# A change to a kernel

A Trainium2 kernel in raw Bass. Each change is traced through the code before it is run; then its result is given, and at the end why.

## The inputs

From the reference program:

~~~python
kernel_name = 'mk_seq_postln_d1_jaxref_r8_03d467'
~~~

The reference program's inputs, by name, type and shape:

~~~text
L0_attn_x: float32 [1, 2048, 128]
L0_attn_W_in: float32 [784, 128]
L0_attn_dt_W: float32 [16, 16]
L0_attn_dt_b: float32 [16]
L0_attn_A_log: float32 [16]
L0_attn_D_param: float32 [16]
L0_attn_W_out: float32 [128, 128]
L0_attn_norm_w: float32 [128]
L0_ffn_keys: float32 [16, 128]
L0_ffn_w1: float32 [16, 512, 128]
L0_ffn_b1: float32 [16, 512]
L0_ffn_w2: float32 [16, 128, 512]
L0_ffn_b2: float32 [16, 128]
L0_ffn_rw: float32 [16, 128]
L0_ffn_rb: float32 [16]
~~~

## The kernel

This version passes the check below. Parts that the changes do not touch are left out, as marked.

~~~python
from contextlib import ExitStack
import numpy as np
import concourse.bass as bass
from concourse import mybir
ALU = mybir.AluOpType
ACT = mybir.ActivationFunctionType
AX_X = mybir.AxisListType.X
F32 = mybir.dt.float32
BF16 = mybir.dt.bfloat16
I32 = mybir.dt.int32
U32 = mybir.dt.uint32
P = 128
D = 128
S = 2048
NT = S // P
H, HD, NS = 16, 8, 16
Q = 64
NC = P // Q
# ... lines 19 to 26 stand in the diff
NP = NT // 2
NA, NB = 4, 10
NF, NM = S * TOPK // P, E // 2
# ... lines 30 to 41 left out
EPS_LN, EPS_RMS = 1e-5, 1e-6
# ... lines 43 to 69 left out
def run_steps(eng, body, n, unroll, lo, last, top=None, first=0):
    hi = lo + (n - lo) // unroll * unroll
# ... lines 72 to 84 left out
def wait_apart(eng, waits, past, past_value):
    waits = [(sem, v if isinstance(v, int) else eng.to_reg(v)) for sem, v in waits]
    eng.wait_ge(past, past_value)
    for sem, v in waits:
        eng.wait_ge(sem, v)
def const_table():
# ... lines 91 to 110 left out
    at, out, n = {}, [], 0
    for k, v in cols.items():
        at[k] = (n, n + v.shape[1])
        n += v.shape[1]
# ... lines 115 to 121 stand in the diff
        return np.broadcast_to(v[None, :], (P, v.shape[0]))
    same = (p // Q) == (np.arange(P)[None] // Q)
    decay = same * ((p <= np.arange(P)[None]) * 1.0 - 0.5)
# ... lines 125 to 132 stand in the diff
        def sb(name, shape, dt=F32):
            return ctx.enter_context(nc.sbuf_tensor(name, shape, dt))
        def sem(name):
            return ctx.enter_context(nc.semaphore(name))
# ... lines 137 to 143 stand in the diff
        rows_all = sb("rows_all", [P, NT, ROW])
        ones, chunk = sb("ones", [P, P]), sb("chunk", [P, 2, P])
        winT = sb("winT", [D, 768])
        woutT = sb("woutT", [D, D])
        wonat, woutn = sb("wonat", [D, D]), sb("woutn", [D, DE])
        kT = sb("kT", [D, 2, E])
        kw, idkw = sb("kw", [D, E]), sb("idkw", [D, DE])
# ... lines 151 to 157 left out
        def view(*shape):
            n = int(np.prod(shape))
            a = shared[:, used[0]:used[0] + n]
            used[0] += n
            if len(shape) > 1:
# ... lines 163 to 172 stand in the diff
        fBz = sb("fBz", [P, NT, NC, H])
        ts, gs = (sb(n, [P, NT * NC, H]) for n in ("ts", "gs"))
        gm, ghalf = sb("gm", [P, NP, CP + 1, 4]), sb("ghalf", [P, NT * NC * 2, 4])
        gmx = sb("gmx", [P, NP, 4 * HD * (CP + 1)])
        hx = sb("hx", [P, 4 * HD * (CP + 1) + CP * NP])
        before = sb("before", [P, P], BF16)
# ... lines 179 to 181 left out
        def two(name, shape, dt=F32):
            return ring(2, name, shape, dt)
        sc01 = [view(H, Q) for i in range(2)]
        cbd = [view(2, NC, HR * Q) for i in range(2)]
# ... lines 186 to 192 stand in the diff
        yr, yg, yT = (two(n, [P, NC, D]) for n in ("yr", "yg", "yT"))
        ysq = sb("ysq", [P, NC, D])
        ss, lns, rs, lnv, rv, rw, xq, nmr = (two(n, [P, NC]) for n in ("ss", "lns", "rs", "lnv", "rv", "rw", "xq", "nmr"))
        bn, mv = two("bn", [P, NC, 6]), two("mv", [P, NC, 2])
# ... lines 197 to 243 left out
        bank = [psum[k][:, i * 512:(i + 1) * 512] for k in ("0", "1", "2", "34", "5", "67") for i in range(len(k))]
# ... lines 245 to 261 left out
        def c(name):
            return cst[:, at[name][0]:at[name][1]]
# ... lines 264 to 282 stand in the diff
                 "xz_dve ds_dve h_dve sm0_dve sm1_dve ys_dve y_dve yg_dve res_dve mv_dve x2_dve xq_dve kl_dve nm_dve lg_dve "
                 "mx_dve ix_dve gd_dve oh_dve pk_dve pl_dve base_dve ohs_dve sli_dve gr_dve gate_dve "
                 "cb_act bd_act b_act yit_act sq_act lns_act rs_act yt_act lnv_act rv_act x2_act pk_act e_act ge_act")
        s1 = {n: sem(n) for n in names.split()}
        sent, sent2 = sems("sent", TOPK), sems("sent_late", TOPK)
        cnt_mm, c2, tb_mm, tab_done = (sem(n) for n in "cnt_mm c2 tb_mm tab_done".split())
        gm_set, c1, tb0_mm, var_dve, rv_pool, ge_pool = (sem(n) for n in "gm_set c1 tb0_mm var_dve rv_pool ge_pool".split())
        names3 = "bt_mm h_mm yb_mm bt_act w1_dve w2_act ht_act yb_dve yw_act c_id id_dve gt_dve"
        s3 = {n: sem(n) for n in names3.split()}
# ... lines 292 to 294 left out
        sf = {n: sem(n) for n in names4.split()}
        y4in, oout = sems("y4in", NG), sem("oout")
# ... lines 297 to 303 stand in the diff
                stage(t)
        def pair(stage, m_, first=0):
            if first <= m_ < NP:
                stage(m_)
        def expert_of(engine, b):
            return expert_at(engine, b.val())
        def expert_at(engine, k):
            _, regs = nc.values_load_multi_w_load_instructions(
                tbi[0:1, 0, bass.ds(k, 1)], engines=[engine], min_val=0,
                max_val=E - 1, skip_runtime_bounds_check_because="the table holds counts cut to E - 1")
            return regs[0]
        @block.sync
        def _(sp):
# ... lines 317 to 329 stand in the diff
            sp.dma_start(w1s[:, :, 0:F + FB], d["w1T"]).then_inc(ld["w1"], 16)
            sp.dma_start(w1s[:, :, F + FB:WB], d["b2"].partition_broadcast(P).rearrange("p (e f) -> p e f", e=E)
                         ).then_inc(ld["b2"], 16)
            sp.dma_start(w2s[:], d["w2T"]).then_inc(ld["w2"], 16)
            sp.wait_ge(tab_done, 1)
            sp.wait_ge(s1["yi_mm"], NT - 2)
            for k in range(TOPK):
                sp.wait_ge(sent[k], 16 * 2 * EARLY)
            def rows_in(s):
# ... lines 339 to 341 left out
                if b.peeled and b.off == NE:
                    sp.wait_ge(tab_done, 2)
                    for k in range(TOPK):
                        sp.wait_ge(sent2[k], 16 * (NT - 2 * EARLY))
# ... lines 346 to 362 left out
            for g in range(NG):
                sp.wait_ge(sf["o_fin"], g + 1)
                for s in range(2):
                    sp.dma_start(d["out"].rearrange("(g s q i) d -> g s i q d", g=NG, s=2, q=NC)[g, s],
                                 o4[g][s * Q:(s + 1) * Q, :, :]).then_inc(oout, 16)
            sp.wait_ge(oout, 16 * 2 * NG)
        @block.tensor
        def _(pe):
            mm = pe.matmul
# ... lines 372 to 421 stand in the diff
                mm(bank[5][:, 32:32 + E], wonat[:, :], idkw[:, D:DE], start=True, stop=True).then_inc(ksq_mm, 1)
            def project(t):
# ... lines 424 to 429 stand in the diff
                    m = pe.transpose(bank[0][:, (j + 1) * P:(j + 2) * P], cb[t % 4][:, 2 + j, :], ident)
                m.then_inc(s1["pj_mm"], 1)
            def project_cb(t):
                after(s1["cb_act"], t)
                after(s1["bd_act"], t)
                pe.wait_ge(ld["win"], 16)
                pe.wait_ge(ld[f"xT{t // 4}"], 16)
                for k, c0 in enumerate((384, 512, 128, 256)):
                    m = mm(bank[2][:, k * P:(k + 1) * P], winT[:, c0:c0 + P], xT_all[:, t * P:(t + 1) * P],
                           start=True, stop=True)
                m.then_inc(s1["cbt_mm"], 1)
            def scores(t):
                after(s1["sm0_dve"], t)
                after(s1["sm1_dve"], t)
# ... lines 444 to 449 stand in the diff
                        for r, b in enumerate(score_banks):
                            rows = slice(r * HR * NS, (r + 1) * HR * NS)
                            m = mm(bank[b][q * Q:(q + 1) * Q, j * P:(j + 1) * P], c_[rows, 2 + j, q * Q:(q + 1) * Q],
# ... lines 453 to 473 stand in the diff
                for j in range(2):
                    for q in range(NC):
                        for s in range(2):
                            m = mm(bank[5][s * Q:(s + 1) * Q, q * D + j * 64:q * D + (j + 1) * 64],
# ... lines 478 to 480 left out
            def y_intra(t):
# ... lines 482 to 489 left out
                for a in (0, 2, 1, 3):
                    if a < 2:
                        pe.wait_ge(s1[f"sm{a}_dve"], t + 1)
# ... lines 493 to 497 left out
            def y_back(m_):
                pick = ident.rearrange("p (c z q w) -> p q c z w", c=4, z=2, q=NC)[:, :, :, 0, :]
                pe.wait_ge(s1["yit_act"], 2 * m_ + 2)
                for a in range(4):
                    for s in range(2):
                        y = bank[5][s * Q:(s + 1) * Q, 0:NC * D].rearrange("p (q a c w) -> p q a c w", q=NC, a=4, c=4)
                        m = mm(y[:, :, a, :, :], yiT[s][:, a * Q:(a + 1) * Q], pick, start=False, stop=(a == 3),
                               skip_group_check=True)
                m.then_inc(s1["y_mm"], 1)
            def skip_products(m_):
                if m_ == 0:
                    pe.wait_ge(wxd_done, 1)
                    pe.wait_ge(wo_done0, 2)
                for q in range(NC):
                    mm(bank[5][:, 256 + q * D:256 + (q + 1) * D], xTp[:, 2 * m_ + q, :], wxd[:, :], start=False, stop=True,
# ... lines 513 to 519 stand in the diff
                for q in range(NC):
                    m = pe.transpose(late[:, q * D:(q + 1) * D], yg[m_ % 2][:, q, :], ident)
                m.then_inc(s1["yt_mm"], 1)
            def out_product(m_):
                if m_ == 0:
                    pe.wait_ge(wo_done0, 2)
                    pe.wait_ge(ld["idn"], 16)
# ... lines 527 to 551 left out
            pe.wait_ge(ld["dtlow"], 16)
            mm(bank[5][:, 0:H], dtlow[:, 0:D], dtlow[:, D:D + H], start=True, stop=True).then_inc(wc_mm, 1)
# ... lines 554 to 577 stand in the diff
                mm(early_tab.rearrange("p (k b) -> p k b", k=2), ones[:, :], dg[:, 0:2, 0:NE], start=True, stop=True
                   ).then_inc(tb0_mm, 1)
# ... lines 580 to 621 left out
            def expert_out(b):
                u = b.slot(2)
                if b.mixed():
# ... lines 625 to 628 left out
                    for f in range(FB):
                        for h in range(2):
                            m = mm(out_bank(u)[h * HB:(h + 1) * HB, :], hT[u][:, f * P + h * HB:f * P + (h + 1) * HB],
                                   w2d[u][:, f, :] if h else w2s[:, bass.ds(ex, 1), f, :], start=(f == 0), stop=(f == FB - 1),
                                   skip_group_check=True)
# ... lines 634 to 706 left out
        def _(ve):
            tt, ts_, stt = ve.tensor_tensor, ve.tensor_scalar, ve.scalar_tensor_tensor
            def after(done, n):
                if n > 0:
                    ve.wait_ge(done, n)
            def by_head(a):
                return a.rearrange("p (h w) -> p h w", h=H)
            def skip_weights(_):
                ve.wait_ge(ld["win"], 16)
                tt(wxd[:].rearrange("p (h w) -> p h w", h=H), winT[:, 0:D].rearrange("p (h w) -> p h w", h=H),
                   sm("D_param").unsqueeze(2).broadcast_to([P, H, HD]), ALU.mult).then_inc(wxd_done, 1)
# ... lines 718 to 726 stand in the diff
            def router_bias(_):
                ve.wait_ge(ksq_mm, 2)
                tt(kb[:], sm("rb"), bank[5][:, 16:16 + E], ALU.subtract).then_inc(kb_done, 1)
            def out_weights(_):
                ve.wait_ge(ld["wout"], 16)
                ts_(woutn[:, 0:D], woutT[:], sm("norm_w"), None, ALU.mult).then_inc(wo_done0, 1)
            def out_keys(_):
                ve.wait_ge(ksq_mm, 2)
                ts_(woutn[:, D:DE], bank[5][:, 32:32 + E], sm("norm_w"), None, ALU.mult).then_inc(wo_done0, 1)
            def row_constants(_):
                ve.wait_ge(ld["cst"], 16)
# ... lines 738 to 768 stand in the diff
                m.then_inc(ts_dve, 1)
                k0, k1 = max(lo * NC - 1, 0), hi * NC - 1
                ve.wait_ge(ts_dve, g + 1)
# ... lines 772 to 778 stand in the diff
                m.then_inc(fB_dve, 1)
            def take_x(t):
                ve.wait_ge(fB_dve, 1 + (t >= NA) + (t >= NB))
                ve.wait_ge(s1["pj_mm"], t + 1)
                after(s1["yi_mm"], t - 3)
                tt(xz[t % 4][:].rearrange("p (h q w) -> p q h w", h=H, q=NC),
                   by_head(bank[0][:, 0:D]).unsqueeze(1).broadcast_to([P, NC, H, HD]),
                   fBz[:, t, :, :].unsqueeze(3).broadcast_to([P, NC, H, HD]), ALU.mult).then_inc(s1["xz_dve"], 1)
            def new_states(m_):
                ve.wait_ge(s1["st_mm"], 2 * m_ + 2)
                ve.wait_ge(gm_pool, 1 + (m_ >= 1) + (m_ >= NP // 2))
# ... lines 790 to 797 left out
            def causal(t, r):
# ... lines 799 to 801 left out
                tt(sc[t % 4][:, r * HH:(r + 1) * HH, :].rearrange("p (b h) i -> p b h i", b=2),
                   two_banks.rearrange("p b (h i) -> p b h i", h=H // 4),
                   sm("causal").unsqueeze(1).unsqueeze(1).broadcast_to([P, 2, H // 4, Q]), ALU.mult).then_inc(s1[f"sm{r}_dve"], 1)
            def causal0(t):
                causal(t, 0)
# ... lines 807 to 813 stand in the diff
                   bank[5][:, 0:NC * D].rearrange("p (q h w) -> p q h w", q=NC, h=H),
                   fC[:, :, m_, :].unsqueeze(3).broadcast_to([P, NC, H, HD]), ALU.mult).then_inc(s1["ys_dve"], 1)
            def y_add(m_):
# ... lines 817 to 829 stand in the diff
                for q in range(NC):
                    m = ve.bn_stats(bn[m_ % 2][:, q, :], out_rows(q))
# ... lines 832 to 849 left out
            def square_sums(m_):
                root_of_var(m_)
                if m_ == NP - 1:
                    tt(rw[m_ % 2][:], rv[m_ % 2][:], rv[m_ % 2][:], ALU.mult).then_inc(rw_dve, 1)
# ... lines 854 to 894 left out
            def next_base(m_):
                now = c("ebase") if m_ == 0 else base[m_ % 2][:]
                tt(base[(m_ + 1) % 2][:], late[:, 320:320 + E], now, ALU.add).then_inc(s1["base_dve"], 1)
            def place(m_):
# ... lines 899 to 901 left out
                tt(pos[m_ % 2][:], late[:, 288:288 + NC * E].rearrange("p (q e) -> p q e", q=NC),
                   now.unsqueeze(1).broadcast_to([P, NC, E]), ALU.add).then_inc(s1["pl_dve"], 1)
# ... lines 904 to 911 left out
            def gates(m_):
# ... lines 913 to 918 left out
                ve.reciprocal(gr[m_ % 2][:], gsum[m_ % 2][:]).then_inc(s1["gr_dve"], 1)
                ve.wait_ge(s1["gr_dve"], m_ + 1)
# ... lines 921 to 964 stand in the diff
            def early_shift():
                ve.wait_ge(c1, 1)
                ts_(nbi[:, 0, :], cnti[:], 7, None, ALU.arith_shift_right).then_inc(c1, 1)
# ... lines 968 to 970 left out
            def early_scan():
                ve.wait_ge(c1, 3)
                ve.tensor_tensor_scan(cum[:], ones[:, 0:E], nbf[:, 0, :], 0.0, ALU.mult, ALU.add).then_inc(c1, 1)
            def early_cut():
                ve.wait_ge(c1, 4)
                ts_(fulls[:, 1:E + 1], cum[:], float(NE), None, ALU.min).then_inc(c1, 1)
            def early_place():
                ve.wait_ge(c1, 5)
                ts_(cmp_[:], fulls[:, 1:E + 1], c("part"), None, ALU.is_le).then_inc(c1, 1)
                tt(ae[:], fulls[:, 1:E + 1], fulls[:, 0:E], ALU.subtract).then_inc(c1, 1)
            def early_expert():
                ve.wait_ge(c1, 6)
                ve.tensor_reduce(ev[:], cmp_[:], AX_X, ALU.add).then_inc(c1, 1)
                tt(cnb[:], cmp_[:], fulls[:, 1:E + 1], ALU.mult).then_inc(c1, 1)
# ... lines 985 to 991 left out
            def early_row():
                ve.wait_ge(c1, 11)
                stt(out=lo_[:], in0=ev[:], scalar=float(S), in1=t2[:], op0=ALU.mult, op1=ALU.add).then_inc(c1, 1)
            def early_diag():
# ... lines 996 to 998 left out
                ts_(dg[:, 1, 0:NE], ident[:, 0:NE], lo_[:, 0:1], None, ALU.mult).then_inc(c1, 1)
# ... lines 1000 to 1003 left out
            def last_var():
                ve.wait_ge(s1["mv_dve"], NP)
                ve.wait_ge(s1["rv_act"], NP - 1)
                ts_(lnv[(NP - 1) % 2][:], mv[(NP - 1) % 2][:, :, 1], sm("eps")[:, 1:2], None, ALU.add).then_inc(var_dve, 1)
            for s in range(1, NP):
# ... lines 1009 to 1015 left out
                pair(gates, s - 3)
                if s == EARLY + 2:
                    early_shift()
                tile(causal0, 2 * s - 1)
                pair(carry, s - 1, first=1)
                if s == EARLY + 2:
                    early_float()
                pair(res_stats, s - 2)
                if s == EARLY + 2:
                    early_scan()
                pair(res_moments, s - 2)
# ... lines 1027 to 1031 left out
                if s == EARLY + 2:
                    early_cut()
                pair(logits, s - 2)
                tile(causal1, 2 * s)
                tile(causal0, 2 * s)
                pair(best, s - 2)
# ... lines 1038 to 1043 stand in the diff
                    early_expert()
                pair(best_ids, s - 2)
                if s == EARLY + 2:
# ... lines 1047 to 1184 left out
            def out_bias(b):
# ... lines 1186 to 1195 left out
                tt(yb[u][:], out_bank(u), w1c[b.slot(RB)][:, F + FB:WB], ALU.add).then_inc(s3["yb_dve"], 1)
            def step3(s):
                for fn, lag in ((ids, 0), (take_w1, -1), (row_ids, 2), (out_bias, 2)):
                    if s.back(lag).live(NBLK):
                        fn(s.back(lag))
            def moe(b):
                step3(Step(0, 4, b, True))
            new_states(7)
            carry(7)
            causal1(15)
            causal0(15)
            place(5)
            gated(6)
# ... lines 1209 to 1213 left out
            ve.wait_ge(ld["w1"], 16)
            ve.wait_ge(ld["b2"], 16)
            ve.wait_ge(s1["yi_mm"], NT - 2)
# ... lines 1217 to 1292 left out
            def sums(g):
                ve.wait_ge(y4in[g], 16)
                tt(s4[g], y4[g][:, :, 0:D], y4[g][:, :, D:2 * D], ALU.add).then_inc(sf["c_fin"], 1)
# ... lines 1296 to 1315 left out
        def _(ac):
            act, cp = ac.activation, ACT.Copy
# ... lines 1318 to 1348 stand in the diff
                ac.wait_ge(s1["h_dve"], m_ + 1)
                after(s1["yc_mm"], m_ - 1)
# ... lines 1351 to 1355 left out
            def cb_copy(t):
                after(s1["yc_mm"], (t - 2) // 2)
                after(s1["sc_mm"], t - 3)
                ac.wait_ge(s1["cbt_mm"], t + 1)
                act(cb[t % 4].rearrange("p k t -> p (k t)"), bank[2][:, :], cp).then_inc(s1["cb_act"], 1)
            def block_diag(t):
                ac.wait_ge(s1["cbt_mm"], t + 1)
                after(s1["sc_mm"], t - 1)
                for h in range(HR):
                    m = act(cbd[t % 2][:, :, :, h * Q:(h + 1) * Q],
                            bank[2][:, 0:2 * P].rearrange("p (j q i) -> p j q i", j=2, q=NC), cp, scale=sm("head2")[:, h:h + 1])
# ... lines 1367 to 1374 stand in the diff
                act(yiT[t % 2][:], turned_y, cp).then_inc(s1["yit_act"], 1)
            def square(m_):
# ... lines 1377 to 1382 left out
            def log_ms(m_):
                ac.wait_ge(s1["sq_act"], m_ + 1)
                after(s1["rs_act"], m_ - 1)
                act(lns[m_ % 2][:], ss[m_ % 2][:], ACT.Ln, scale=1.0 / D, bias=sm("eps")[:, 0:1]).then_inc(s1["lns_act"], 1)
            def inv_rms(m_):
                ac.wait_ge(s1["lns_act"], m_ + 1)
                after(s1["yg_dve"], m_ - 1)
                act(rs[m_ % 2][:], lns[m_ % 2][:], ACT.Exp, scale=-0.5).then_inc(s1["rs_act"], 1)
            def yT_copy(m_):
                ac.wait_ge(s1["yt_mm"], m_ + 1)
                after(s1["wo_mm"], m_ - 1)
                act(yT[m_ % 2][:].rearrange("p q d -> p (q d)"), late[:, 0:NC * D], cp).then_inc(s1["yt_act"], 1)
            def log_var(m_):
                ac.wait_ge(s1["mv_dve"], m_ + 1)
                after(s1["rv_act"], m_ - 1)
                act(lnv[m_ % 2][:], mv[m_ % 2][:, :, 1], ACT.Ln, bias=sm("eps")[:, 1:2]).then_inc(s1["lnv_act"], 1)
            def inv_dev(m_):
# ... lines 1400 to 1403 left out
                act(rw[m_ % 2][:], lnv[m_ % 2][:], ACT.Exp, scale=-1.0).then_inc(s1["rv_act"], 1)
            def rows_normed(m_):
                ac.wait_ge(s1["nm_dve"], m_ + 1)
                ac.wait_ge(s1["lg_dve"], m_ + 1)
                for q in range(NC):
                    m = act(rows_all[:, 2 * m_ + q, 0:D], out_rows(q), ACT.Identity, scale=rv[m_ % 2][:, q:q + 1],
                            bias=nmr[m_ % 2][:, q:q + 1])
                m.then_inc(s1["x2_act"], 1)
            def ids_packed(m_):
                ac.wait_ge(s1["ix_dve"], m_ + 1)
                act(rows_all[:, 2 * m_:2 * m_ + 2, RA:RI], i8[m_ % 2][:, :, 0:TOPK], cp).then_inc(s1["pk_act"], 1)
            def gate_exp(m_):
                ac.wait_ge(s1["gd_dve"], m_ + 1)
                after(s1["gate_dve"], m_ - 1)
# ... lines 1418 to 1454 stand in the diff
                tile(yiT_copy, 2 * s - 1)
                pair(rows_normed, s - 2)
# ... lines 1457 to 1460 left out
                if s < NP - 1:
                    pair(square, s - 1, first=0)
                tile(cb_copy, 2 * s + 2, first=4)
                if s < NP - 1:
# ... lines 1465 to 1470 stand in the diff
                if s < NP - 1:
                    tile(yiT_copy, 2 * s, first=2)
                tile(take_b, 2 * s + 2, first=4)
                tile(cb_copy, 2 * s + 3, first=5)
                if s < NP - 1:
                    pair(states_out, s, first=1)
# ... lines 1477 to 1480 left out
            def bt_copy(b):
# ... lines 1482 to 1484 left out
                act(xbT[b.slot(2)][:], turned_rows(), cp).then_inc(s3["bt_act"], 1)
            def gelu(b):
# ... lines 1487 to 1497 left out
                for f in range(FB):
                    m = act(hT[u][:, f * P:(f + 1) * P], hidden_bank(u)[:, f * P:(f + 1) * P], ACT.Gelu,
                            bias=w[:, F + f:F + f + 1])
# ... lines 1501 to 1554 left out
            def shifted(g):
                ac.wait_ge(sf["sh_fin"], g + 1)
                for t in range(GT):
                    at_t = g * GT + t
                    m = act(o4[g][:, t, :], bank[g][:, t * D:(t + 1) * D], ACT.Identity, scale=rv4[:, at_t:at_t + 1],
                            bias=sh4[:, at_t:at_t + 1])
# ... lines 1561 to 1568 left out
        def _(po):
# ... lines 1570 to 1621 left out
                po.tensor_tensor(of_chunks, of_chunks, sm("head16").unsqueeze(1).broadcast_to([P, k1 - k0, H]),
                                 ALU.mult).then_inc(gm_set, 1)
# ... lines 1624 to 1671 left out
def kernel(**inputs):
# ... lines 1673 to 1678 left out
    win = a["L0_attn_W_in"]
# ... lines 1680 to 1702 left out
~~~

## The check

Each version is built for the chip and then run in the instruction-level simulator with its race detector on. The run must end, and the outputs must be finite and agree with the reference within bounds. A version can fail by a data race, a semaphore race, a deadlock, NaN or inf, wrong values, a read of memory that it has not written, or a refusal by the build. The simulator fills memory that was never written with NaN and refuses most reads of bytes that still belong to an earlier tile.

## Change 1, to the kernel above

~~~diff
--- before.py
+++ after.py
@@ -19,8 +19,7 @@
 HH = H // 2
 CP = 2 * NC
 HR = H // 8
-ZG = 4
-NZ = -(-NT // ZG)
+XG = 4
 DE = D + 16
 E, TOPK, F = 16, 4, 512
 FB = F // P
@@ -115,7 +114,7 @@
         out.append(v.astype(np.float32))
     return at, np.ascontiguousarray(np.concatenate(out, 1))
 SMALL = {"dt_b": (0, 16), "A_log": (16, 32), "D_param": (32, 48), "rb": (48, 64), "norm_w": (64, 65), "eps": (65, 67),
-         "decay": (67, 195), "causal": (195, 259), "head2": (259, 261), "head16": (261, 277)}
+         "decay": (67, 195), "causal": (195, 259), "head2": (259, 261), "head16": (261, 277), "dt_bT": (277, 278)}
 def small_table(dt_b, a_log, d_param, rb, norm_w):
     p = np.arange(P)[:, None]
     def rep(v):
@@ -125,8 +124,9 @@
     causal = (p % Q <= np.arange(Q)[None]) * 1.0
     head2 = (p % (HR * NS) // NS == np.arange(HR)[None]) * 1.0
     head16 = (p // NS == np.arange(H)[None] % HH) * 1.0
+    dt_bt = np.tile(np.concatenate([dt_b, np.zeros(H)]), 4)[:, None]
     return np.concatenate([rep(dt_b), rep(a_log), rep(d_param), rep(rb), norm_w[:, None],
-                           rep(np.array([EPS_RMS, EPS_LN])), decay, causal, head2, head16], 1).astype(np.float32)
+                           rep(np.array([EPS_RMS, EPS_LN])), decay, causal, head2, head16, dt_bt], 1).astype(np.float32)
 def block_and_moe(nc, d, debug=None):
     at, _ = const_table()
     with ExitStack() as ctx:
@@ -137,7 +137,7 @@
         def sems(name, n):
             return [sem(f"{name}{i}") for i in range(n)]
         cst = sb("cst", [P, at["of_half"][1]])
-        small = sb("small", [P, SMALL["head16"][1]])
+        small = sb("small", [P, SMALL["dt_bT"][1]])
         dtlow = sb("dtlow", [16, D + 16])
         xT_all = sb("xT_all", [D, S])
         xTp = sb("xTp", [D, NT, P])
@@ -163,10 +163,10 @@
                 names = " ".join("abcd"[:len(shape)])
                 a = a.rearrange(f"p ({names}) -> p {names}", **dict(zip("abcd", shape)))
             return a
-        wdt = sb("wdt", [D, H])
+        wdt = sb("wdt", [D, 2 * H])
+        dtT = sb("dtT", [P, XG * P])
         wxd = sb("wxd", [D, D])
-        sil_all = sb("sil_all", [P, NT, D])
-        dtu, dta, dts, dA = (sb(n, [P, NT, H]) for n in ("dtu", "dta", "dts", "dA"))
+        dta, dts, dA = (sb(n, [P, NT, H]) for n in ("dta", "dts", "dA"))
         expA = sb("expA", [P, H])
         fC = sb("fC", [P, NC, NP, H])
         fE = sb("fE", [P, NT, H])
@@ -186,7 +186,9 @@
         used[0] = 4096
         cb = [view(4, P) for i in range(4)]
         sc = sc01 + [view(H, Q) for i in range(2)]
-        bs = two("bs", [P, H * NS])
+        bz = sb("bz", [P, 4, H * NS + D])
+        ez = sb("ez", [P, NC, D])
+        sil = two("sil", [P, NC, D])
         xz = ring(4, "xz", [P, NC * D])
         yiT = two("yiT", [P, NC * D])
         hs = two("hs", [P, CP, 2, D // 2])
@@ -264,19 +266,21 @@
         def sm(name):
             return small[:, SMALL[name][0]:SMALL[name][1]]
         ident = c("ident")
-        Z_BANKS, DT_BANKS = (6, 1, 3, 4), (6, 1)
-        def decay_sums(g):
-            return bank[5][:, P:2 * P] if g == 0 else bank[1][:, 0:2 * (NB - NA) * H]
+        dt_turned = bank[6][:, :].rearrange("p (t h) -> p t h", t=NT)[:, :, 0:H]
+        decay_sums = bank[3][:, 0:2 * NT * H]
         def chunk_totals(g, k):
-            w = (NA, NB - NA, NT - NB)[g] * H
-            return bank[7][:, k * w:(k + 1) * w] if g == 0 else bank[1][:, (2 + k) * w:(3 + k) * w]
+            lo, hi = GROUPS[g]
+            return bank[1][:, k * NT * H + lo * H:k * NT * H + hi * H]
+        def z_of(m_):
+            return bz[:, 2 * m_ % 4:2 * m_ % 4 + 2, H * NS:H * NS + D]
         ld = {k: sem("ld_" + k) for k in "cst small dtlow xT0 xT1 xT2 xT3 win wout won k idn w1 w2 b2".split()}
         zero_set, zero_out = sem("zero_set"), sem("zero_out")
-        z_mm, sil_act, wxd_done, xTp_pool = sem("z_mm"), sem("sil_act"), sem("wxd_done"), sem("xTp_pool")
-        wc_mm, wc_cp, dtp_mm, dec_mm, dta_dve, exp_act, ln_act, expa_act = (
-            sem(n) for n in "wc_mm wc_cp dtp_mm dec_mm dta_dve exp_act ln_act expa_act".split())
-        dtu_dve, dts_dve, dA_dve, ts_dve, gs_dve, fE_act, fC_act, gx_act, fB_dve, gm_pool = (
-            sem(n) for n in "dtu_dve dts_dve dA_dve ts_dve gs_dve fE_act fC_act gx_act fB_dve gm_pool".split())
+        wxd_done, xTp_pool = sem("wxd_done"), sem("xTp_pool")
+        z_act, zu_dve, z_dve = sem("z_act"), sem("zu_dve"), sem("z_dve")
+        wc_mm, wc_cp, dtp_mm, dec_mm, dtc_dta_dve, dtc_exp_act, ln_act, expa_act = (
+            sem(n) for n in "wc_mm wc_cp dtp_mm dec_mm dtc_dta_dve dtc_exp_act ln_act expa_act".split())
+        dts_dve, dA_dve, ts_dve, gs_dve, fE_act, fC_act, gx_act, fB_dve, gm_pool = (
+            sem(n) for n in "dts_dve dA_dve ts_dve gs_dve fE_act fC_act gx_act fB_dve gm_pool".split())
         ksq_done, ksq_mm, kb_done, wo_done0, set_dve, ones_dve, bf_done, kw_dve, hs_set, gsum_dve, rw_dve, turn_set = (
             sem(n) for n in "ksq_done ksq_mm kb_done wo_done0 set_dve ones_dve bf_done kw_dve hs_set gsum_dve rw_dve turn_set".split())
         names = ("cbt_mm pj_mm st_mm sc_mm yc_mm yi_mm y_mm yt_mm wo_mm pos_mm "
@@ -297,7 +301,6 @@
         block = ctx.enter_context(nc.Block())
         LINKS_DG = 15
         N3, LO3 = NBLK + 2, (NE + 7) // 4 * 4
-        DT_GROUPS = ((0, NA), (NA, NT))
         GROUPS = ((0, NA), (NA, NB), (NB, NT))
         def tile(stage, t, first=0):
             if first <= t < NT:
@@ -317,13 +320,13 @@
             def load(k, dst, src):
                 sp.dma_start(dst, src).then_inc(ld[k], 16)
             load("dtlow", dtlow[:], d["dtlow"])
+            for g in range(2, 4):
+                load(f"xT{g}", xT_all[:, g * 4 * P:(g + 1) * 4 * P], d["xT"][:, g * 4 * P:(g + 1) * 4 * P])
+            load("idn", idkw[:, 0:D], d["consts"][:, at["ident"][0]:at["ident"][1]])
             load("k", kT[:], d["kT"])
             load("win", winT[:], d["winT"])
-            for g in range(2, 4):
-                load(f"xT{g}", xT_all[:, g * 4 * P:(g + 1) * 4 * P], d["xT"][:, g * 4 * P:(g + 1) * 4 * P])
-            for k, dst, src in (("cst", cst, "consts"), ("wout", woutT, "woutT"), ("won", wonat, "wout")):
+            for k, dst, src in (("won", wonat, "wout"), ("wout", woutT, "woutT"), ("cst", cst, "consts")):
                 load(k, dst[:], d[src])
-            load("idn", idkw[:, 0:D], d["consts"][:, at["ident"][0]:at["ident"][1]])
             sp.wait_ge(zero_set, 1)
             sp.dma_start(xrows.rearrange("(e r) w -> r e w", e=E)[0:P, :, :],
                          zrow[:].unsqueeze(1).broadcast_to([P, E, ROW])).then_inc(zero_out, 16)
@@ -372,50 +375,41 @@
             def after(done, n):
                 if n > 0:
                     pe.wait_ge(done, n)
-            def dt_products(g):
-                lo, hi = DT_GROUPS[g]
-                if g == 1:
-                    pe.wait_ge(sil_act, 2)
-                for t in range(lo, hi):
-                    if t % 4 == 0:
-                        pe.wait_ge(ld[f"xT{t // 4}"], 16)
-                    m = mm(bank[DT_BANKS[g]][:, t * H:(t + 1) * H], xT_all[:, t * P:(t + 1) * P], wdt[:, :], start=True, stop=True)
+            def dt_products(_):
+                for g in range(4):
+                    pe.wait_ge(ld[f"xT{g}"], 16)
+                    m = mm(bank[7][32 * g:32 * g + 32, :], wdt[:, :], xT_all[:, g * XG * P:(g + 1) * XG * P], start=True, stop=True,
+                           skip_group_check=True)
                 m.then_inc(dtp_mm, 1)
-            def decays(g):
-                lo, hi = GROUPS[g]
-                w = (hi - lo) * H
-                dAg = dA[:, lo:hi, :].rearrange("p t h -> p (t h)")
-                by_pair = dA[:, lo:hi, :].rearrange("p (m s) h -> p m s h", s=2)
-                pe.wait_ge(dA_dve, 1 + (g > 0))
-                if g == 2:
-                    pe.wait_ge(fE_act, 2)
-                    pe.wait_ge(fC_act, 2)
-                    pe.wait_ge(ts_dve, 2)
-                mm(decay_sums(g)[:, 0:w], sm("decay"), dAg, start=True, stop=True)
+            def dt_turns(_):
+                pe.wait_ge(ld["idn"], 16)
+                pe.wait_ge(dtc_exp_act, 1)
+                pe.wait_ge(dtc_dta_dve, 1)
+                for j in range(4):
+                    m = pe.transpose(bank[6][:, :].rearrange("p (g j h) -> p g j h", g=4, j=4)[:, :, j, :], dtT[:, j * P:(j + 1) * P],
+                                     idkw[:, 0:D])
+                m.then_inc(dtp_mm, 1)
+            def decays(_):
+                w = NT * H
+                dAf = dA[:].rearrange("p t h -> p (t h)")
+                by_pair = dA[:].rearrange("p (m s) h -> p m s h", s=2)
+                pe.wait_ge(dA_dve, 1)
+                mm(decay_sums[:, 0:w], sm("decay"), dAf, start=True, stop=True).then_inc(dec_mm, 1)
                 for k in range(2):
-                    mm(chunk_totals(g, k), chunk[:, k, :], dAg, start=True, stop=True)
+                    m = mm(bank[1][:, k * w:(k + 1) * w], chunk[:, k, :], dAf, start=True, stop=True)
+                m.then_inc(dec_mm, 1)
+                pe.wait_ge(fE_act, 1)
                 for s in range(2):
                     for q in range(NC):
-                        m = mm(decay_sums(g)[s * Q:(s + 1) * Q, w + q * w // 2:w + (q + 1) * w // 2].rearrange(
+                        m = mm(decay_sums[s * Q:(s + 1) * Q, w + q * w // 2:w + (q + 1) * w // 2].rearrange(
                             "p (m h) -> p m h", h=H), sm("decay")[:, q * Q:(q + 1) * Q], by_pair[:, :, s, :],
                             start=True, stop=True, skip_group_check=True)
                 m.then_inc(dec_mm, 1)
             def key_sums(_):
                 pe.wait_ge(kw_dve, 1)
                 mm(bank[5][:, 16:16 + E], ones[:, :], kw[:, :], start=True, stop=True).then_inc(ksq_mm, 1)
-            def z_products(g):
-                if g == 0:
-                    pe.wait_ge(ld["win"], 16)
-                    pe.wait_ge(dtu_dve, 1)
-                for k in range(g * ZG, min(g * ZG + ZG, NT)):
-                    pe.wait_ge(xTp_pool, k // 4 + 1)
-                    m = mm(bank[Z_BANKS[g]][:, (k - g * ZG) * D:(k - g * ZG + 1) * D], xTp[:, k, :], winT[:, 640:768],
-                           start=True, stop=True)
-                m.then_inc(z_mm, 1)
             def key_squares(_):
                 pe.wait_ge(ksq_done, 1)
-                pe.wait_ge(fE_act, 1)
-                pe.wait_ge(fC_act, 1)
                 pe.wait_ge(ld["won"], 16)
                 mm(bank[5][:, 16:16 + E], ones[:, :], ksq[:, :], start=True, stop=True)
                 pe.wait_ge(kw_dve, 2)
@@ -424,6 +418,8 @@
                 after(s1["b_act"], t)
                 pe.wait_ge(s1["cb_act"], t + 1)
                 mm(bank[0][:, 0:D], xT_all[:, t * P:(t + 1) * P], winT[:, 0:D], start=True, stop=True)
+                pe.wait_ge(xTp_pool, t // XG + 1)
+                mm(bank[0][:, 3 * P:3 * P + D], xTp[:, t, :], winT[:, 640:768], start=True, stop=True)
                 if t == 0:
                     pe.wait_ge(ld["cst"], 16)
                 for j in range(2):
@@ -444,6 +440,9 @@
                 pe.wait_ge(s1["cb_act"], t + 1)
                 pe.wait_ge(s1["bd_act"], t + 1)
                 after(s1["ds_dve"], (t + 1) // 2)
+                if t == 0:
+                    pe.wait_ge(fE_act, 1)
+                    pe.wait_ge(fC_act, 1)
                 c_ = cb[t % 4]
                 for j in range(2):
                     for q in range(NC):
@@ -453,21 +452,16 @@
                                    cbd[t % 2][rows, j, q, :], start=True, stop=True, skip_group_check=True)
                 m.then_inc(s1["sc_mm"], 1)
             def states(t):
-                if t == 0:
-                    pe.wait_ge(ts_dve, 1)
                 pe.wait_ge(s1["b_act"], t + 1)
                 after(s1["sm1_dve"], t)
                 after(s1["ds_dve"], t // 2)
                 for g in range(2 * H // 4):
                     j, r = divmod(g, 4)
                     to = states_at[r * HR * NS:(r + 1) * HR * NS, j * Q:(j + 1) * Q].rearrange("p (a s x) -> p a s x", a=2, s=2)
-                    m = mm(to[:, :, t % 2, :], bs[t % 2][:, g * 32:(g + 1) * 32],
+                    m = mm(to[:, :, t % 2, :], bz[:, t % 4, g * 32:(g + 1) * 32],
                            xz[t % 4][:, g * 32:(g + 1) * 32].rearrange("p (a x) -> p a x", a=2), start=True, stop=True, skip_group_check=True)
                 m.then_inc(s1["st_mm"], 1)
             def y_cross(m_):
-                if m_ == 0:
-                    pe.wait_ge(fE_act, 1)
-                    pe.wait_ge(fC_act, 1)
                 pe.wait_ge(s1["e_act"], m_ + 1)
                 pe.wait_ge(s1["cb_act"], 2 * m_ + 2)
                 pe.wait_ge(s1["yit_act"], 2 * m_ + 2)
@@ -513,7 +507,6 @@
                        skip_group_check=True)
             def y_transpose(m_):
                 if m_ == 0:
-                    pe.wait_ge(fC_act, 3)
                     pe.wait_ge(ts_dve, 3)
                 pe.wait_ge(s1["yg_dve"], m_ + 1)
                 after(s1["base_dve"], m_)
@@ -554,24 +547,18 @@
             pe.wait_ge(wc_cp, 1)
             pe.wait_ge(ld["small"], 16)
             pe.wait_ge(ones_dve, 1)
+            dt_products(0)
             key_sums(0)
-            dt_products(0)
-            for g in range(NZ - 2):
-                z_products(g)
+            dt_turns(0)
+            project_cb(0)
+            key_squares(0)
+            project(0)
             decays(0)
-            for g in range(NZ - 2, NZ):
-                z_products(g)
-            project_cb(0)
-            dt_products(1)
-            project(0)
             project_cb(1)
             states(0)
             scores(0)
-            decays(1)
             project(1)
             project_cb(2)
-            decays(2)
-            key_squares(0)
             states(1)
             def early_blocks():
                 pe.wait_ge(c1, 13)
@@ -718,9 +705,10 @@
             def router_weights(_):
                 ve.wait_ge(ld["k"], 16)
                 tt(ksq[:], kT[:, 0, :], kT[:, 0, :], ALU.mult).then_inc(ksq_done, 1)
-            def router_keys(_):
+            def router_sums(_):
                 ve.wait_ge(ld["k"], 16)
                 stt(out=kw[:], in0=kT[:, 0, :], scalar=2.0, in1=kT[:, 1, :], op0=ALU.mult, op1=ALU.add).then_inc(kw_dve, 1)
+            def router_keys(_):
                 ve.wait_ge(ksq_mm, 1)
                 stt(out=idkw[:, D:DE], in0=bank[5][:, 16:16 + E], scalar=-1.0 / D, in1=kw[:], op0=ALU.mult,
                     op1=ALU.add).then_inc(kw_dve, 1)
@@ -738,31 +726,23 @@
                 ve.tensor_copy(before[:], c("before"))
                 ve.tensor_copy(ones16[:], ones[:]).then_inc(bf_done, 1)
                 ve.tensor_copy(rows_all[:, :, RI:RG], c("tokid").rearrange("p (t k) -> p t k", t=NT))
-            def dt_inputs(g):
-                lo, hi = DT_GROUPS[g]
-                n = hi - lo
-                ve.wait_ge(dtp_mm, g + 1)
-                tt(dtu[:, lo:hi, :], bank[DT_BANKS[g]][:, lo * H:hi * H].rearrange("p (t h) -> p t h", t=n),
-                   sm("dt_b").unsqueeze(1).broadcast_to([P, n, H]), ALU.add).then_inc(dtu_dve, 1)
-                ve.wait_ge(dtu_dve, g + 1)
-                stt(out=dta[:, lo:hi, :], in0=dtu[:, lo:hi, :], scalar=-1.0, in1=dtu[:, lo:hi, :], op0=ALU.mult,
-                    op1=ALU.min).then_inc(dta_dve, 1)
-            def dt_steps(g):
-                lo, hi = DT_GROUPS[g]
-                n = hi - lo
-                ve.wait_ge(ln_act, g + 1)
-                stt(out=dts[:, lo:hi, :], in0=dtu[:, lo:hi, :], scalar=0.0, in1=dta[:, lo:hi, :], op0=ALU.max,
+            def dt_copy(_):
+                ve.wait_ge(dtp_mm, 1)
+                ts_(dtT[:, 2 * P:4 * P], bank[7][:, 2 * P:4 * P], sm("dt_bT"), None, ALU.add).then_inc(dtc_dta_dve, 1)
+            def dt_inputs(_):
+                ve.wait_ge(dtp_mm, 2)
+                ts_(dta[:], dt_turned, 0.0, -1.0, ALU.max, ALU.mult).then_inc(dtc_dta_dve, 1)
+            def dt_steps(_):
+                ve.wait_ge(ln_act, 1)
+                stt(out=dts[:], in0=dt_turned, scalar=0.0, in1=dta[:], op0=ALU.max,
                     op1=ALU.add).then_inc(dts_dve, 1)
-                ve.wait_ge(dts_dve, g + 1)
+                ve.wait_ge(dts_dve, 1)
                 ve.wait_ge(expa_act, 1)
-                stt(out=dA[:, lo:hi, :], in0=dts[:, lo:hi, :], scalar=-1.0,
-                    in1=expA[:].unsqueeze(1).broadcast_to([P, n, H]), op0=ALU.mult, op1=ALU.mult).then_inc(dA_dve, 1)
+                stt(out=dA[:], in0=dts[:], scalar=-1.0, in1=expA[:].unsqueeze(1).broadcast_to([P, NT, H]), op0=ALU.mult,
+                    op1=ALU.mult).then_inc(dA_dve, 1)
             def chunk_sums(g):
                 lo, hi = GROUPS[g]
-                ve.wait_ge(dec_mm, g + 1)
-                if g > 0:
-                    ve.wait_ge(fE_act, g + 1)
-                    ve.wait_ge(fC_act, g + 1)
+                ve.wait_ge(dec_mm, 2)
                 tq = ts[:].rearrange("p (t q) h -> p t q h", q=NC)
                 for q in range(NC):
                     m = ve.tensor_copy(tq[:, lo:hi, q, :], chunk_totals(g, q).rearrange("p (t h) -> p t h", h=H))
@@ -772,7 +752,7 @@
                 tt(gs[:, k0:k1, :], ts[:, k0:k1, :], ts[:, k0 + 1:k1 + 1, :], ALU.add).then_inc(gs_dve, 1)
             def input_factors(g):
                 lo, hi = GROUPS[g]
-                ve.wait_ge(fE_act, g + 1)
+                ve.wait_ge(fE_act, 1)
                 for q in range(NC):
                     r = slice(q * Q, (q + 1) * Q)
                     m = tt(fBz[r, lo:hi, q, :], dts[r, lo:hi, :], fE[r, lo:hi, :], ALU.mult)
@@ -807,7 +787,7 @@
             def causal1(t):
                 causal(t, 1)
             def y_scale(m_):
-                ve.wait_ge(fC_act, 1 + (m_ >= NA // 2) + (m_ >= NB // 2))
+                ve.wait_ge(fC_act, 1)
                 ve.wait_ge(s1["y_mm"], m_ + 1)
                 after(s1["sq_act"], m_ - 1)
                 tt(yr[m_ % 2][:].rearrange("p q (h w) -> p q h w", h=H),
@@ -817,13 +797,18 @@
                 ve.wait_ge(s1["ys_dve"], m_ + 1)
                 y = yr[m_ % 2][:].rearrange("p q d -> p (q d)")
                 tt(y, y, bank[5][:, 256:256 + NC * D], ALU.add).then_inc(s1["y_dve"], 1)
+            def z_silu(m_):
+                ve.wait_ge(z_act, m_ + 1)
+                ts_(ez[:], ez[:], 1.0, None, ALU.add).then_inc(zu_dve, 1)
+                ve.wait_ge(zu_dve, m_ + 1)
+                tt(sil[m_ % 2][:], z_of(m_), ez[:], ALU.mult).then_inc(z_dve, 1)
             def gated(m_):
                 ve.wait_ge(s1["rs_act"], m_ + 1)
-                ve.wait_ge(sil_act, (2 * m_ + 1) // ZG + 1)
+                ve.wait_ge(z_dve, m_ + 1)
                 after(s1["yt_mm"], m_ - 1)
                 for q in range(NC):
                     m = stt(out=yg[m_ % 2][:, q, :], in0=yr[m_ % 2][:, q, :], scalar=rs[m_ % 2][:, q:q + 1],
-                            in1=sil_all[:, 2 * m_ + q, :], op0=ALU.mult, op1=ALU.mult)
+                            in1=sil[m_ % 2][:, q, :], op0=ALU.mult, op1=ALU.mult)
                 m.then_inc(s1["yg_dve"], 1)
             def res_stats(m_):
                 ve.wait_ge(s1["wo_mm"], m_ + 1)
@@ -921,44 +906,46 @@
                 tt(rows_all[:, 2 * m_:2 * m_ + 2, RG:ROW], ge[m_ % 2][:], gr[m_ % 2][:].unsqueeze(2).broadcast_to([P, NC, TOPK]),
                    ALU.mult).then_inc(s1["gate_dve"], 1)
             ve.memset(turned_y, 0.0).then_inc(turn_set, 1)
+            ve.memset(ones[:], 1.0).then_inc(set_dve, 1)
+            ve.memset(wdt[:, H:2 * H], 0.0)
             for k in range(2):
                 ve.memset(chunk[:, k, :], 0.0).then_inc(set_dve, 1)
-            ve.memset(ones[:], 1.0).then_inc(set_dve, 1)
             ve.memset(zrow[:], 0.0).then_inc(zero_set, 1)
-            ve.memset(fBz[:], 0.0).then_inc(set_dve, 1)
-            ve.wait_ge(set_dve, 2)
+            ve.wait_ge(wc_mm, 1)
+            ve.tensor_copy(wdt[:, 0:H], bank[5][:, 0:H]).then_inc(wc_cp, 1)
+            ve.wait_ge(set_dve, 3)
             for k in range(2):
                 m = ve.memset(chunk[k * Q:(k + 1) * Q, k, :], 1.0)
             m.then_inc(ones_dve, 1)
-            ve.wait_ge(wc_mm, 1)
-            ve.tensor_copy(wdt[:], bank[5][:, 0:H]).then_inc(wc_cp, 1)
-            router_keys(0)
+            ve.memset(fBz[:], 0.0).then_inc(set_dve, 1)
             ve.memset(fulls[:, 0:1], 0.0)
             ve.memset(pen[:, 0:NE], 0.0)
             ve.memset(gs[:, NT * NC - 1, :], 0.0).then_inc(set_dve, 1)
             ve.wait_ge(ld["small"], 16)
-            skip_weights(0)
+            dt_copy(0)
+            router_sums(0)
             dt_inputs(0)
+            router_keys(0)
             router_weights(0)
             dt_steps(0)
-            dt_inputs(1)
+            skip_weights(0)
+            out_weights(0)
             input_factors(0)
             take_x(0)
-            dt_steps(1)
-            out_weights(0)
             chunk_sums(0)
-            causal1(0)
-            input_factors(1)
-            chunk_sums(1)
-            causal0(0)
-            take_x(1)
-            row_constants(0)
-            chunk_sums(2)
-            input_factors(2)
             router_bias(0)
             out_keys(0)
+            causal1(0)
+            causal0(0)
+            input_factors(1)
+            take_x(1)
+            chunk_sums(1)
+            chunk_sums(2)
             new_states(0)
             carry(0)
+            input_factors(2)
+            row_constants(0)
+            z_silu(0)
             def early_units():
                 ve.wait_ge(s1["base_dve"], EARLY)
                 tt(cnti[:], base[EARLY % 2][:], c("ebase"), ALU.subtract).then_inc(c1, 1)
@@ -1038,6 +1025,7 @@
                 pair(y_scale, s - 1)
                 pair(below_best, s - 2)
                 pair(y_add, s - 1)
+                pair(z_silu, s)
                 if s == EARLY + 2:
                     early_place()
                 if s == EARLY + 2:
@@ -1318,31 +1306,29 @@
             def after(done, n):
                 if n > 0:
                     ac.wait_ge(done, n)
-            def softplus_parts(g):
-                lo, hi = DT_GROUPS[g]
-                ac.wait_ge(dta_dve, g + 1)
-                act(dta[:, lo:hi, :], dta[:, lo:hi, :], ACT.Exp).then_inc(exp_act, 1)
-                ac.wait_ge(exp_act, g + 1)
-                act(dta[:, lo:hi, :], dta[:, lo:hi, :], ACT.Ln, bias=ones[:, 0:1]).then_inc(ln_act, 1)
-            def input_decay(g):
-                lo, hi = GROUPS[g]
-                w = (hi - lo) * H
-                ac.wait_ge(dec_mm, g + 1)
-                act(fE[:, lo:hi, :].rearrange("p t h -> p (t h)"), decay_sums(g)[:, 0:w], ACT.Exp, scale=-1.0).then_inc(fE_act, 1)
-            def output_decay(g):
-                lo, hi = GROUPS[g]
-                w = (hi - lo) * H
-                act(fC[:, :, lo // 2:hi // 2, :], decay_sums(g)[:, w:2 * w].rearrange("p (q m h) -> p q m h", q=NC, h=H),
-                    ACT.Exp).then_inc(fC_act, 1)
+            def dt_copy(_):
+                ac.wait_ge(dtp_mm, 1)
+                act(dtT[:, 0:2 * P], bank[7][:, 0:2 * P], ACT.Identity, bias=sm("dt_bT")).then_inc(dtc_exp_act, 1)
+            def softplus_parts(_):
+                ac.wait_ge(dtc_dta_dve, 2)
+                act(dta[:], dta[:], ACT.Exp).then_inc(dtc_exp_act, 1)
+                ac.wait_ge(dtc_exp_act, 2)
+                act(dta[:], dta[:], ACT.Ln, bias=ones[:, 0:1]).then_inc(ln_act, 1)
+            def input_decay(_):
+                ac.wait_ge(dec_mm, 1)
+                act(fE[:].rearrange("p t h -> p (t h)"), decay_sums[:, 0:NT * H], ACT.Exp, scale=-1.0).then_inc(fE_act, 1)
+            def output_decay(_):
+                ac.wait_ge(dec_mm, 3)
+                act(fC[:], decay_sums[:, NT * H:2 * NT * H].rearrange("p (q m h) -> p q m h", q=NC, h=H), ACT.Exp).then_inc(fC_act, 1)
             def chunk_decay(g):
                 lo, hi = GROUPS[g]
                 k0, k1 = max(lo * NC - 1, 0), hi * NC - (g < 2)
                 ac.wait_ge(gs_dve, g + 1)
                 act(gs[:, k0:k1, :], gs[:, k0:k1, :], ACT.Exp, scale=0.5).then_inc(gx_act, 1)
-            def silu(g):
-                ac.wait_ge(z_mm, g + 1)
-                n = min(ZG, NT - g * ZG)
-                act(sil_all[:, g * ZG:g * ZG + n, :].rearrange("p k d -> p (k d)"), bank[Z_BANKS[g]][:, 0:n * D], ACT.Silu).then_inc(sil_act, 1)
+            def z_exp(m_):
+                ac.wait_ge(s1["b_act"], 2 * m_ + 2)
+                after(z_dve, m_)
+                act(ez[:], z_of(m_), ACT.Exp, scale=-1.0).then_inc(z_act, 1)
             def states_out(m_):
                 if m_ == 0:
                     ac.wait_ge(hs_set, 1)
@@ -1367,8 +1353,9 @@
                 m.then_inc(s1["bd_act"], 1)
             def take_b(t):
                 ac.wait_ge(s1["xz_dve"], t + 1)
-                after(s1["st_mm"], t - 1)
-                act(bs[t % 2][:], bank[0][:, 128:384], cp).then_inc(s1["b_act"], 1)
+                after(s1["st_mm"], t - 3)
+                after(z_dve, (t - 2) // 2)
+                act(bz[:, t % 4, :], bank[0][:, 128:512], cp).then_inc(s1["b_act"], 1)
             def yiT_copy(t):
                 ac.wait_ge(s1["yi_mm"], t + 1)
                 after(s1["y_mm"], t // 2)
@@ -1418,37 +1405,31 @@
                 for q in range(NC):
                     m = act(ge[m_ % 2][:, q, :], gd[m_ % 2][:, q, :], ACT.Exp, accum_out=gsum[m_ % 2][:, q:q + 1])
                 m.then_inc(s1["ge_act"], 1)
-            ac.dma_start(xT_all[:, 0:4 * P], d["xT"][:, 0:4 * P]).then_inc(ld["xT0"], 16)
+            for g in range(2):
+                ac.dma_start(xT_all[:, g * 4 * P:(g + 1) * 4 * P], d["xT"][:, g * 4 * P:(g + 1) * 4 * P]).then_inc(ld[f"xT{g}"], 16)
             ac.dma_start(small[:], d["small"]).then_inc(ld["small"], 16)
-            ac.dma_start(xT_all[:, 4 * P:8 * P], d["xT"][:, 4 * P:8 * P]).then_inc(ld["xT1"], 16)
             ac.preload_act_table_set("natural_log_exp_and_others")
             ac.wait_ge(ld["small"], 16)
             act(expA[:], sm("A_log"), ACT.Exp).then_inc(expa_act, 1)
-            ac.wait_ge(set_dve, 3)
+            ac.wait_ge(set_dve, 1)
+            dt_copy(0)
             softplus_parts(0)
-            for g in range(NZ):
-                silu(g)
-            ac.preload_act_table_set("natural_log_exp_and_others")
+            cb_copy(0)
             input_decay(0)
-            cb_copy(0)
             block_diag(0)
-            softplus_parts(1)
+            output_decay(0)
+            take_b(0)
             cb_copy(1)
-            take_b(0)
+            chunk_decay(0)
             block_diag(1)
-            chunk_decay(0)
-            input_decay(1)
-            output_decay(1)
-            output_decay(0)
+            take_b(1)
             chunk_decay(1)
             cb_copy(2)
-            take_b(1)
-            input_decay(2)
-            output_decay(2)
             chunk_decay(2)
             states_out(0)
             block_diag(2)
             yiT_copy(0)
+            z_exp(0)
             take_b(2)
             cb_copy(3)
             for s in range(1, NP):
@@ -1465,6 +1446,7 @@
                     pair(log_ms, s - 1, first=0)
                 if s < NP - 1:
                     pair(inv_rms, s - 1, first=0)
+                pair(z_exp, s, first=1)
                 tile(block_diag, 2 * s + 2, first=4)
                 if s < NP - 1:
                     pair(yT_copy, s - 1, first=0)
~~~

### Trace

1. The hunks in order.
   - Constants: `ZG`, `NZ` go; `XG = 4` comes. `SMALL` gains `dt_bT` (277, 278), and `small` grows to 278 columns.
   - Buffers: `wdt` becomes [D, 32]; `dtT` [P, 512], `bz` [P, 4, 384], `ez` and a two-deep `sil` come; `sil_all`, `dtu`, `bs` go.
   - PSUM: `dt_turned` in bank 6, `decay_sums` in bank 3, chunk totals in bank 1, dt products in bank 7, z in bank 0 columns 384:512.
   - Semaphores: `z_act`, `zu_dve`, `z_dve`, `dtc_dta_dve`, `dtc_exp_act` come; `z_mm`, `sil_act`, `dta_dve`, `exp_act`, `dtu_dve` go.
   - Loads are reordered; xT1 now comes before small on ScalarE's queue.
   - PE: `dt_products`, `dt_turns`, `decays`, `key_squares`, `project`, `scores`, `states`, `y_cross`, `y_transpose` and the prologue change; `z_products` goes.
   - VectorE: `router_sums`, `router_keys`, `dt_copy`, `dt_inputs`, `dt_steps`, `chunk_sums`, `input_factors`, `y_scale`, `z_silu`, `gated` and the prologue change.
   - ScalarE: `dt_copy`, softplus, decays, `z_exp`, `take_b` and the prologue change.

2. Small table: the columns before the addition end at 277. `np.tile(concat(16, 16 zeros), 4)` has 128 rows, so `[:, None]` is [128, 1]. Partition 32g+h holds `dt_b[h]`. This agrees with a 32-column `wdt` product placed at partitions 32g.

3. `wdt`: `ve.memset(wdt[:, H:2 * H], 0.0)` precedes the copy into `wdt[:, 0:H]` with `wc_cp`. VectorE is strict FIFO, and PE waits `wc_cp` 1. Every stationary byte is written before use.

4. `dt_products`: four matmuls write bank 7, partitions 0:32, 32:64, 64:96 and 96:128, 512 columns each. That is one full bank in four different quadrants, so each start flag clears only its own quadrant. Only the last increments `dtp_mm`; matmuls complete in program order, so value 1 covers all four.

5. Who reads bank 7? ScalarE: `ac.wait_ge(dtp_mm, 1)`, then `act(dtT[:, 0:2 * P], bank[7][:, 0:2 * P], ACT.Identity, ...)`. VectorE: `ve.wait_ge(dtp_mm, 1)`, then `ts_(dtT[:, 2 * P:4 * P], bank[7][:, 2 * P:4 * P], ...)`. Both cover 128 partitions, hence all four quadrants of one 2 KiB bank. Does anything order them? ScalarE's earlier waits are `ld["small"]` and `set_dve` 1, which VectorE's first `ones` memset meets. VectorE's earlier waits are `wc_mm`, `set_dve` 3 and `ld["small"]`. Neither waits for the other's `dtc_` semaphore before its copy. PE joins both only afterwards, in `dt_turns`.

6. Does a read beside a read matter when the columns differ? The Trainium skill's PSUM page says that two different engines in one bank and quadrant collide, ScalarE read against VectorE read included, also at disjoint columns, and that readers then mostly get wrong data. The removed code kept to this: `chunk_sums` for g > 0, where totals and decay sums share bank 1, waited `fE_act` and `fC_act`, although both sides only read. For g = 0 they lay in banks 7 and 5 and no wait stood. The new `dt_copy` pair has no such wait. Both engines are released by the same increment, so the copies can start together.

7. `dt_turns`: the output view `(g j h)` at j takes 4 groups of 32, so t = 4g+j and the token is 512g+128j, matching `dt_turned`. It waits `dtc_exp_act` 1 and `dtc_dta_dve` 1. Each semaphore is raised by one engine in order: copy is 1, then Exp or `dt_inputs` is 2. No mixed count arises.

8. Softplus arithmetic: the old `dta` was min(-u, u) = -|u|. The new line `ts_(dta[:], dt_turned, 0.0, -1.0, ALU.max, ALU.mult)` gives -max(u, 0). The result is max(u, 0) + ln(1 + exp(-max(u, 0))). At u = -2 this is ln 2 = 0.693, against 0.127. Values are wrong for every negative u.

9. Gate arithmetic: `z_exp` gives e^-z, `z_silu` adds 1, then `tt(sil, z_of(m_), ez[:], ALU.mult)`. At z = 1 this is 1.368, against 0.731. `gated` multiplies again, so no division restores it. A second value fault, finite for moderate z.

10. `decays`: bank 3 gets columns 0:256 (`dec_mm` 1), bank 1 the totals (`dec_mm` 2), then `pe.wait_ge(fE_act, 1)` before bank 3 columns 256:512 (`dec_mm` 3). `input_decay` waits 1, `chunk_sums` 2, `output_decay` 3. Bank 3 is thus handed over in turn. `dA_dve` 1 follows both `dt_turned` reads, so bank 6 is drained by then.

11. Could `scores(0)` destroy bank 3 or bank 1? For t = 0 it waits `fE_act` 1 and `fC_act` 1, which cover bank 3. The definition of `score_banks` is left out. Previously `decays(1)` wrote bank 1 after `scores(0)` without an `sm` wait, which does not fit bank 1 as a score bank. `y_transpose` still waits `ts_dve` 3.

12. Prologue cycle: PE `project(0)` needs `cb_act` 1, which ScalarE raises after softplus, before `input_decay`. `decays` needs `dA_dve`, which VectorE reaches after `router_keys` (`ksq_mm` 1, issued before `dt_turns`). `key_squares` needs `kw_dve` 2 and `ksq_done`, both raised before `dt_steps`. `take_b(0)` needs `xz_dve` 1, after `fE_act` 1, which ScalarE has already raised. `take_x(1)` needs `project(1)`, which waits `b_act` 1 and `cb_act` 2. No cycle in the printed order.

13. Ring `bz`: `take_b(4)` reuses slot 0 and waits `st_mm` 1 and `z_dve` 1. `take_b(15)` reuses slot 3 and waits `st_mm` 12 and `z_dve` 6, covering tile 11. `z_exp(m_)` waits `b_act` 2m+2 and `z_dve` m, so the single `ez` is free. `z_silu` waits `zu_dve` before its product. The new ring is ordered.

14. Ranking. The formulas of steps 8 and 9 certainly give wrong values, but these show only when outputs are compared. Earlier, the two `dt_copy` reads of bank 7 stand unordered on two engines in every schedule, just after the first products. The forecast is a PSUM bank conflict reported first, with wrong values as the failure if read-against-read on one bank is not reported. The careful semaphores and real dataflow do not plainly mark a timing stub.

Verdict before the run: it fails with a data race (chance of passing: 3 in 100).

### Result

The version failed with a data race.

~~~text
PsumBankConflict: PSUM bank conflict (core 0): Activation READ(bank67) and the earlier DVE READ(bank67) both use PSUM bank 7, partitions 0-31, and nothing orders them: the earlier instruction is DVE instruction #14 and engine Activation is only synchronized with DVE instructions through #9.
Prior Instruction I-4758 : DVE TensorScalarPtr wait:S[dtp_mm]>=1 out=[dt.float32@dtT_set+256:[[512, 128], [1, 256]]] in=[dt.float32@bank67_set+768:[[1024, 128], [1, 256]], dt.float32@small_set+277:[[278, 128], [1, 1]]] op0=AluOpType.add reverse0=False op1=AluOpType.bypass reverse1=False apply_transpose=False is_tensor_scalar_addr=False is_scalar_tensor_tensor=False is_tensor_tensor_scan=False negate_second_output=False  update:S[dtc_dta_dve]++1
Current Instruction I-6974 : ACT Activation wait:S[dtp_mm]>=1 out=[dt.float32@dtT_set:[[512, 128], [1, 256]]] in=[dt.float32@bank67_set+512:[[1024, 128], [1, 256]], dt.float32@small_set+277:[[278, 128], [1, 1]], 1, 0] func=ActivationFunctionType.Identity  update:S[dtc_exp_act]++1
~~~

## Trying a fix

Steps 5 and 6 found it: Activation I-6974 and DVE I-4758, instruction #14, both read bank67, PSUM bank 7, after dtp_mm 1, while Activation has synchronized only through #9. Activation must wait for dtc_dta_dve 1. Steps 8 and 9 also hold: softplus needs -|u|, and the gate needs a reciprocal.

~~~diff
--- before.py
+++ after.py
@@ -732,5 +732,7 @@
             def dt_inputs(_):
                 ve.wait_ge(dtp_mm, 2)
-                ts_(dta[:], dt_turned, 0.0, -1.0, ALU.max, ALU.mult).then_inc(dtc_dta_dve, 1)
+                ts_(dts[:], dt_turned, 0.0, -2.0, ALU.max, ALU.mult).then_inc(dtc_dta_dve, 1)
+                ve.wait_ge(dtc_dta_dve, 2)
+                tt(dta[:], dt_turned, dts[:], ALU.add).then_inc(dtc_dta_dve, 1)
             def dt_steps(_):
                 ve.wait_ge(ln_act, 1)
@@ -801,5 +803,7 @@
                 ve.wait_ge(z_act, m_ + 1)
                 ts_(ez[:], ez[:], 1.0, None, ALU.add).then_inc(zu_dve, 1)
-                ve.wait_ge(zu_dve, m_ + 1)
+                ve.wait_ge(zu_dve, 2 * m_ + 1)
+                ve.reciprocal(ez[:], ez[:]).then_inc(zu_dve, 1)
+                ve.wait_ge(zu_dve, 2 * m_ + 2)
                 tt(sil[m_ % 2][:], z_of(m_), ez[:], ALU.mult).then_inc(z_dve, 1)
             def gated(m_):
@@ -1309,7 +1313,8 @@
             def dt_copy(_):
                 ac.wait_ge(dtp_mm, 1)
+                ac.wait_ge(dtc_dta_dve, 1)
                 act(dtT[:, 0:2 * P], bank[7][:, 0:2 * P], ACT.Identity, bias=sm("dt_bT")).then_inc(dtc_exp_act, 1)
             def softplus_parts(_):
-                ac.wait_ge(dtc_dta_dve, 2)
+                ac.wait_ge(dtc_dta_dve, 3)
                 act(dta[:], dta[:], ACT.Exp).then_inc(dtc_exp_act, 1)
                 ac.wait_ge(dtc_exp_act, 2)
~~~

The bank 7 copies become ordered, and no cycle arises, since VectorE's copy needs nothing from ScalarE's. The scratch in dts gives u - 2max(u, 0) = -|u|, so dtc_dta_dve reaches 3 before Exp. Each pair raises zu_dve twice, and the waits count that. A left-out bank owner or a further hidden conflict in the reordered prologue remains the main risk, but the printed handovers look ordered. Chance of passing: 77 in 100.

The patched version passed the check.

The run confirms the patch as a whole; the patched version was not run on a chip. The added `ac.wait_ge(dtc_dta_dve, 1)` cures the collision by real order and gives up the overlap of the two `dt_copy` reads, while the split of the copy stays. The softplus and gate hunks correct the arithmetic of steps 8 and 9, but no run tested a hunk alone. The printed code shows no other place to mend.

## Why change 1 failed

The rule is the one on the Trainium skill's PSUM page: two engines must be kept apart by bank and quadrant, two reads included. A wait of both on the same producer does not order them with each other.

Before the change VectorE alone read the dt products, in `dt_inputs`, and ScalarE took `dta` from SBUF, so no second reader existed. By the skill page a chip whose two copies overlap raises `PSUM_COLLISION`.

The trace in hindsight. Steps 5 and 6 decided it.

The value faults of steps 8 and 9 follow from the printed arithmetic, but the failing run stopped earlier, so their effect was not run. The patched version has neither: it forms -|u| in two VectorE instructions, and it takes `ve.reciprocal` of 1 + e^-z before the multiply by z.

Step 11 rested on the left-out `score_banks`. The patched version keeps the printed prologue order and the `bz` ring of steps 12 and 13, and its run met neither a deadlock nor a race. That run does not show where the score banks lie.

To carry over. When a change splits the evacuation of one PSUM bank between ScalarE and VectorE by columns, check that a wait orders the two reads or that each half has its own bank; a shared producer wait orders neither.
